# A change to a kernel

A Trainium2 kernel in raw Bass. Each change is traced through the code before it is run; then its result is given, and at the end why.

## The inputs

From the reference program:

~~~python
kernel_name = 'mk_decoder_postln_d1_seqx_r2_bb03a1'
~~~

The reference program's inputs, by name, type and shape:

~~~text
x: float32 [4, 1024, 512]
ctx_1024: float32 [4, 1024, 512]
mask_Bx1xSxS2_ik1: int32 [4, 1, 1024, 1024]
L0_attn_Wq: float32 [512, 512]
L0_attn_bq: float32 [512]
L0_attn_Wk: float32 [512, 512]
L0_attn_bk: float32 [512]
L0_attn_Wv: float32 [512, 512]
L0_attn_bv: float32 [512]
L0_attn_Wf: float32 [512, 512]
L0_attn_bf: float32 [512]
L0_ffn_w_gate: float32 [1536, 512]
L0_ffn_w_up: float32 [1536, 512]
L0_ffn_w_down: float32 [512, 1536]
~~~

## The kernel

This version passes the check below. Parts that the changes do not touch are left out, as marked.

~~~python
from contextlib import ExitStack
import numpy as np
import concourse.bass as bass
from concourse import mybir
F32 = mybir.dt.float32
F16 = mybir.dt.float16
BF16 = mybir.dt.bfloat16
I32 = mybir.dt.int32
I16 = mybir.dt.int16
U16 = mybir.dt.uint16
ALU = mybir.AluOpType
ACT = mybir.ActivationFunctionType
AX = mybir.AxisListType
RMAX = bass.bass_isa.ReduceOp.max
ds = bass.ds
P = 128
B, S, D = 4, 1024, 512
H, HD = 16, 32
F = 1536
T = B * S
KT = D // P
FT = F // P
ST = S // P
GT = 512
NG = T // GT
TG = GT // P
# ... lines 27 to 29 left out
BIG = 32768.0
SM = float(1.0 / np.sqrt(HD))
# ... lines 32 to 47 left out
    def sem(self, name):
        self.sems.append(self.nc.alloc_semaphore(name=name))
        return self.sems[-1]
def make_identities(nc, kit):
# ... lines 52 to 55 left out
    made = kit.sem("id_made")
    with nc.Block() as block:
        @block.gpsimd
        def _(pool):
# ... lines 60 to 62 left out
            for t, v in (("idf", 1.0), ("idh", 1.0), ("idbig", BIG)):
                nc.gpsimd.affine_select(out=c[t][:], in_=c[t][:], compare_op=ALU.not_equal, fill=v, base=0,
                                        pattern=[[-1, P]], channel_multiplier=1).then_inc(made, 1)
            pool.wait_ge(made, 6)
    return c
def token_group(x, g):
    return x[ds(g * GT, GT), :].rearrange("(t p) n -> p t n", p=P)
# ... lines 70 to 72 left out
        self.turned, self.hi_done, self.lo_done = kit.sem(f"{name}_turned"), kit.sem(f"{name}_hi"), kit.sem(f"{name}_lo")
# ... lines 74 to 91 left out
WT = 9
ORDER = "o0 u0 c0 o1 c1 o2 m0 u1 c2 o3 w0 c3 o4 m1 u2 o5 w1 x0 o6 m2 u3 x1 o7 w2 x2 o8 m3 x3 o9 w3 o10 o11 w4".split()
AHEAD = {0: "m0", 1: "w0", 2: "m1", 3: "w1", 4: "m2", 5: "w2", 6: "m3", 7: "w3", 9: "w4"}
def preparation_phase(nc, c, x, Wq, bq, Wk, bk, Wv, bv, qk_dram, v_dram, context, k2_dram, v2_dram,
# ... lines 96 to 98 left out
    NW = 3
    with ExitStack() as ctx:
        kit = Kit(nc, ctx)
        sb, sem = kit.sb, kit.sem
# ... lines 103 to 107 left out
        xs = [sb(f"xs{v}", [P, TG, D], F32) for v in range(2)]
# ... lines 109 to 113 left out
        cs = [sb(f"cs{v}", [P, TG, D], F32) for v in range(2)]
# ... lines 115 to 117 left out
        m32 = [sb(f"m32_{j}", [P, S], I32)[:] for j in range(2)] + [flat(w32[1], I32)[:, j * S:(j + 1) * S] for j in range(2)]
# ... lines 119 to 128 left out
        tr = Turner(kit, "prep", c)
# ... lines 130 to 132 left out
        w_in, wsplit, x_in = [sem(f"w_in{j}") for j in range(3)], sem("w_split"), [sem(f"x_in{v}") for v in range(2)]
        b_in, b_all, one = sem("b_in"), sem("b_all"), sem("ones_set")
        summed, y_done, h_done, l_done = sem("summed"), sem("y_done"), sem("h_done"), sem("l_done")
        q_out, k_out, v_out = sem("q_out"), sem("k_out"), sem("v_out")
        c_in, uh_done, ul_done = [sem(f"c_in{v}") for v in range(2)], sem("uh_done"), sem("ul_done")
        c_out, u_out = sem("c_out"), sem("u_out")
        m_in, mb_out, nk_out = [sem(f"m_in{j}") for j in range(TG)], [sem(f"mb_out{j}") for j in range(TG)], sem("nk_out")
        m_made, m_turned, m_copied = sem("m_made"), sem("m_turned"), sem("m_copied")
        g_in, g_out = [sem(f"g_in{j}") for j in range(NW)], [sem(f"g_out{j}") for j in range(NW)]
        g_steps, g_quant, g_turned, g_hi, g_lo = (sem(f"g_{n}") for n in ("steps", "quant", "turned", "hi_done", "lo_done"))
# ... lines 143 to 147 left out
        def x_bank(g, d):
            return g * (2 * KT) + 2 * KT + d
        def weight_tile(v, n):
            k = n + 5 * v
            return k if k < WT else None
        with nc.Block() as block:
# ... lines 154 to 160 stand in the diff
                    sp.dma_start(w[k % NW][:], src).then_inc(g_in[k % NW], 16)
                def rows(dram, i):
                    return dram[ds(i * H, H)].rearrange("h p t w -> p h (t w)")
                for k in range(KT):
                    sp.dma_start(w32[0][:, k], Wq[k * P:(k + 1) * P, :]).then_inc(w_in[0], 16)
                sp.dma_start(xs[0][:], token_group(x, 0)).then_inc(x_in[0], 16)
                for k in range(KT):
                    sp.dma_start(w32[1][:, k], Wk[k * P:(k + 1) * P, :]).then_inc(w_in[1], 16)
                sp.dma_start(xs[1][:], token_group(x, 1)).then_inc(x_in[1], 16)
                for k in range(KT):
                    sp.dma_start(w32[2][:, k], Wv[k * P:(k + 1) * P, :]).then_inc(w_in[2], 16)
                for v in range(2):
                    sp.dma_start(cs[v][:], token_group(context, v)).then_inc(c_in[v], 16)
                for j in range(2):
                    load_mask(j, j)
                for k in range(NW):
                    load_weight(0, k)
# ... lines 178 to 188 stand in the diff
                                sp.wait_ge(l_done, g * NO + n + 1 + 4)
                                for j in range(2):
                                    sp.dma_start(qk_dram[n // 4 * 2 + j][i, :, v * GT:(v + 1) * GT].rearrange("(k p) t -> p k t", p=P),
                                                 qk[:, n // 4, j]).then_inc((q_out, k_out)[n // 4], 16)
                            if kind == "o" and n == NO - 1 and v == 1:
                                sp.wait_ge(l_done, g * NO + NO + 4)
                                sp.dma_start(rows(v_dram, i), v65[:].rearrange("p h t w -> p h (t w)")).then_inc(v_out, 16)
                            if kind == "u" and n == TG - 1:
# ... lines 197 to 203 stand in the diff
                                    sp.dma_start(k2_dram[j][i, :, v * GT:(v + 1) * GT].rearrange("(k p) t -> p k t", p=P),
                                                 src[:]).then_inc(c_out, 16)
# ... lines 206 to 212 stand in the diff
                                    sp.dma_start(nm_dram[i, :, v * GT:(v + 1) * GT].rearrange("(k p) q -> p k q", p=P),
                                                 nk[:].rearrange("p k t q -> p k (t q)")).then_inc(nk_out, 16)
# ... lines 215 to 225 stand in the diff
                sp.wait_ge(nk_out, 16 * NG)
                for s in (v_out, u_out):
# ... lines 228 to 246 stand in the diff
                        for e in ORDER:
                            kind, n = e[0], int(e[1:])
                            if kind == "o":
# ... lines 250 to 259 left out
                                             for a, b in ((xh[v], wh[2]), (xh[v], wl[2]), (xl[v], wh[2]))]
                                split_matmuls(nc, acc[n % 4][:], terms).then_inc(summed, 1)
# ... lines 262 to 268 stand in the diff
                                pe.wait_ge(m_made, (g * TG + n) * 2 + 2)
                                pe.wait_ge(m_copied, g * TG + n)
                                for k in range(ST):
                                    mm = nc.tensor.transpose(mask_t[:, k, :], nq[n][:, k * P:(k + 1) * P], c["idh"][:])
                                mm.then_inc(m_turned, 1)
                            if kind == "w" and weight_tile(v, n) is not None:
                                k = weight_tile(v, n)
                                pe.wait_ge(g_quant, i * WT + k + 1)
                                pe.wait_ge(g_lo, i * WT + k)
# ... lines 278 to 283 stand in the diff
                    for s in range(4):
                        act.dma_start(bias[s * HD:(s + 1) * HD, j, :],
# ... lines 286 to 290 left out
                for d in range(KT):
# ... lines 292 to 298 stand in the diff
                            kind, n = e[0], int(e[1:])
                            if kind == "o" and n < 8:
                                act.wait_ge(summed, g * NO + n + 1)
                                act.wait_ge(l_done, g * NO + max(n + 1, 4))
                                nc.scalar.activation(y32[:, n % 4], acc[n % 4][:], ACT.Identity, scale=1.0 / WSCALE,
                                                     bias=bias[:, n // 4, n % 4:n % 4 + 1]).then_inc(y_done, 1)
                            if kind == "u":
                                act.wait_ge(c_in[v], i * 16 + 16)
                                if n == 0 and v == 0:
                                    act.wait_ge(u_out, i * 16)
                                nc.scalar.copy(u65[:, :, v * TG + n, 0:HD], by_head(cs[v][:, n])).then_inc(uh_done, 1)
                            if kind == "c":
# ... lines 311 to 317 stand in the diff
                                if n == 0:
                                    act.wait_ge(nk_out, g * 16)
                                nc.scalar.copy(nk[:, :, n, :], mask_t[:]).then_inc(m_copied, 1)
                            if kind == "w" and weight_tile(v, n) is not None:
                                k = weight_tile(v, n)
# ... lines 323 to 328 stand in the diff
                dve.sem_inc(l_done, 4)
                tr.prime(dve)
                def split_projection(j):
                    src = w32[j]
                    dve.wait_ge(w_in[j], 16 * KT)
                    nc.vector.tensor_scalar(src[:], src[:], WSCALE, None, ALU.mult).then_inc(one, 1)
# ... lines 335 to 343 left out
                def quantise(i, k):
                    n = i * WT + k
                    dve.wait_ge(g_in[k % NW], i * 48 + (k // NW * 16 + 16))
                    dve.wait_ge(g_quant, n)
                    nc.vector.tensor_reduce(wscale[:], blocks(w[k % NW]), AX.X, ALU.max, apply_absolute_value=True).then_inc(g_steps, 1)
                    dve.wait_ge(g_steps, n * 5 + 1)
                    nc.vector.tensor_scalar(wscale[:], wscale[:], 1.0 / 7.0, 1e-12, ALU.mult, ALU.max).then_inc(g_steps, 1)
# ... lines 351 to 353 left out
                    nc.vector.tensor_tensor(blocks(wr), blocks(w[k % NW]), spread(winv), ALU.mult).then_inc(g_steps, 1)
# ... lines 355 to 357 left out
                    nc.vector.tensor_tensor(blocks(wq[k % NW]), blocks(wr), spread(wscale), ALU.mult).then_inc(g_quant, 1)
                def mask_inputs(g, v, n):
                    if n == 0:
                        dve.wait_ge(wsplit, 3)
                    dve.wait_ge(m_in[n], g * 16 + 16)
                    dve.wait_ge(mb_out[n], g * 16)
                    dve.wait_ge(m_turned, g * TG)
                    nc.vector.tensor_scalar(mb[n], m32[n], 0.0, -BIG * BIG, ALU.is_equal, ALU.mult).then_inc(m_made, 1)
                    nc.vector.tensor_scalar(nq[n], m32[n], 0.0, -BIG, ALU.is_equal, ALU.mult).then_inc(m_made, 1)
# ... lines 367 to 370 left out
                for d in range(KT):
# ... lines 372 to 378 stand in the diff
                            kind, n = e[0], int(e[1:])
                            if kind == "o":
# ... lines 381 to 390 left out
                                else:
# ... lines 392 to 396 left out
                                    nc.vector.scalar_tensor_tensor(out=y32[:, tt], in0=acc[n % 4][:], scalar=1.0 / WSCALE, in1=bvb[:],
                                                                   op0=ALU.mult, op1=ALU.add).then_inc(y_done, 1)
                                    dve.wait_ge(y_done, g * NO + n + 5)
                                    if v == 0:
                                        dve.wait_ge(v_out, i * 16)
# ... lines 402 to 419 stand in the diff
                            kind, n = e[0], int(e[1:])
                            if kind == "o":
# ... lines 422 to 429 left out
                            if kind == "u":
# ... lines 431 to 436 stand in the diff
BIG_FIRST = (7, 0, 6, 1, 5, 2, 4, 3), (0, 7, 1, 6, 2, 5, 3, 4)
SCALE = 2
HB = 4
NI = B * H // HB
# ... lines 441 to 443 left out
def attention_phase(nc, c, name, causal, q_dram, k_dram, v_dram, out_dram, mb_dram=None, nm_dram=None, place_dram=None, kept=None, spare=None):
    with ExitStack() as ctx:
        kit = Kit(nc, ctx)
        SLEAD, ELEAD, NPP = 19, 6, 4
        NPR = PAIR * NPP
        PW = PAIR * S
        sem = lambda n: kit.sem(f"{name}_{n}")
        sb = lambda n, s, d: kit.sb(f"{name}_{n}", s, d)
        qa = [sb(f"qa{j}", [P, S], F16) for j in range(NQK)]
        ka = [sb(f"ka{j}", [P, S], F16) for j in range(NQK)]
        kx = [sb(f"kx{j}", [2 * HD, GT], F16) for j in range(0 if causal else NQK)]
# ... lines 455 to 467 left out
        qk_in = [sem(f"qk_in{j}") for j in range(NQK)]
# ... lines 469 to 475 left out
        pv_done = sem("pv_done")
# ... lines 477 to 483 stand in the diff
            slopes = sb("slopes", [P, H], F32)
            ramp = [sb(f"ramp{j}", [P, S], F32) for j in range(2)]
            tri = [sb(f"tri{j}", [P, P], F16) for j in range(2)]
            SW = S + ST
            place = sb("place", [H, S], F16)
            at_q, own, slope = sb("at_q", [H, S], F32), sb("own", [P, H], F32), sb("slope", [P, 1], F32)
            placed, place_out, place_in = sem("placed"), sem("place_out"), [sem(f"place_in{j}") for j in range(NQK)]
# ... lines 491 to 496 stand in the diff
            mb_in, nm_in = [sem(f"mb_in{j}") for j in range(ST)], [sem(f"nm_in{j}") for j in range(ST)]
        def key_range(n, qt):
            if not causal:
# ... lines 500 to 522 left out
        KR = 3 * HD + (2 if causal else 1)
# ... lines 524 to 553 left out
        def lows_by(u, vector):
            if vector:
                return sum(on_vector(m) for m in range(u + 1))
            return sum(lows_of(m) is not None for m in range(u + 1)) + (lows_of(u) is None)
        LV, LG = lows_by(HB * UH - 1, True), sum(lows_of(m) is not None for m in range(HB * UH))
        def within(last, u):
            return not last or u < HB * UH
# ... lines 561 to 573 stand in the diff
                def load_max(i, n):
                    sp.wait_ge(row_made, i * HB + n + 1)
                    sp.dma_start(qa[n % NQK][3 * HD:3 * HD + 1, :].rearrange("o (a c) -> o a c", a=ST),
                                 mrow[n % NQK][:]).then_inc(mrow_in[n % NQK], 16)
                def load_place(i, n):
                    slot = (i * HB + n) % H
                    sp.dma_start(qa[n % NQK][3 * HD + 1:3 * HD + 2, :], place_dram[ds(slot, 1), :]).then_inc(place_in[n % NQK], 16)
                def load_strip(i, n):
                    slot = (i * HB + n) % H
                    sp.dma_start(strip[n % NQK][:], strips[:].rearrange("p n w -> p (n w)")[:, ds(slot * SW, SW)]).then_inc(strip_in[n % NQK], 16)
                def store(i):
                    sp.wait_ge(o_scaled, i * HB + HB + 1)
                    columns = ds(i % (H // HB) * (HB * HD), HB * HD)
# ... lines 587 to 591 left out
                def load_mb(b, qt):
                    sp.dma_start(mb[qt], mb_dram[ds(b * S + qt * P, P), :]).then_inc(mb_in[qt], 16)
                def load_nm(b, kt):
                    sp.dma_start(nm[kt], nm_dram.rearrange("b k q -> (b k) q")[ds(b * S + kt * P, P), :]).then_inc(nm_in[kt], 16)
                def step(i, t, last, next_batch=None, first=False):
# ... lines 597 to 611 left out
                    if next_batch is not None:
# ... lines 613 to 620 left out
                        if t == HB * UH - 1:
# ... lines 622 to 656 stand in the diff
                for t in range(HB * UH):
                    step(NB - 1, t, False, None if causal else 1)
                with sp.Fori(1, B - 1) as b:
                    with sp.Fori(0, NB - 1) as g:
# ... lines 661 to 671 left out
                for j in range(NQK):
                    sp.wait_ge(qk_in[j], QKS * (NI + 1))
                    sp.wait_ge(v_in[j], 16 * (NI + 1 if j < NQK - 1 else NI))
                    if causal:
                        sp.wait_ge(strip_in[j], 16 * (NI + 1))
                        sp.wait_ge(place_in[j], 16 * (NI + 1))
            @block.tensor
            def _(pe):
                def scores(i, u):
                    n, at, qt = rows_of(u)
                    j, slot = n % NQK, u
# ... lines 683 to 696 left out
                def turn_max(i, n, cc, last=False):
                    pe.wait_ge(taken, i * (HB * UH) + (min(n + 1, HB) if last else n + 1) * UH + 2)
                    pe.wait_ge(expd, i * CS + cc + 1)
                    nc.tensor.transpose(stp[cc % 2][0:ST, 0:P], qmax[n % 2][:], c["idf"][:]).then_inc(chunked, 1)
# ... lines 701 to 703 left out
                def late_max(i, u, last):
                    if u % UH == TURN and within(last, u):
                        turn_max(i, u // UH + 1, turn_before(u), last)
                def key_scores(i, u):
                    n, at, kt = keys_of(u)
                    j = n % NQK
                    if at == 0:
# ... lines 711 to 716 stand in the diff
                    for q0, q1 in chunks(n, kt):
                        pe.wait_ge(expd, i * CS + cc + 1)
                        w, out = q1 - q0, stp[cc % 2]
                        lhs = ka[j][0:KR, kt * P:(kt + 1) * P]
                        diag = causal and q0 <= kt * P < q1
                        mm = nc.tensor.matmul(out[:, 0:w], lhs, qa[j][0:KR, q0:q1], start=True, stop=causal)
                        if diag:
                            d = kt * P - q0
                            mm = nc.tensor.matmul(out[:, d:d + P], c["idbig"][:], tri[n % 2][:], start=False, stop=True, skip_group_check=True)
                        if not causal:
                            mm = nc.tensor.matmul(out[:, 0:w], c["idbig"][:], nm[kt][:, q0:q1], start=False, stop=True)
                        mm.then_inc(chunked, 1)
                        cc += 1
                def values(i, u):
                    n, at, kt = keys_of(u)
                    if at == 0:
                        pe.wait_ge(v_in[n % NQK], i * 16 + 16)
                        pe.wait_ge(o_read, (i * HB + n) * 2 + 2)
                    pe.wait_ge(expd, i * CS + chunks_by(u) + 2)
                    if on_vector(u):
                        pe.wait_ge(lo_v, i * LV + lows_by(u, True))
                    else:
                        pe.wait_ge(lo_g, i * LG + lows_by(u, False))
                    a, z = query_range(n, kt)
                    j, b = spot(u)
                    high, rest = high_of(u), plo[j][:, b:b + width(u)]
                    for qt in range(a // P, z // P):
                        q = slice(qt * P - a, qt * P - a + P)
                        out = ob[qt // 4]
                        first = at == 0 and qt % 4 == 0
                        last_kt = at == max(keys_of(n * UH + k)[1] for k in range(UH)
                                            if query_range(n, keys_of(n * UH + k)[2])[0] <= qt * P < query_range(n, keys_of(n * UH + k)[2])[1])
                        nc.tensor.matmul(out[:, qt % 4, :], high[:, q], vh[n % NQK][:, kt, :], start=first, stop=False, skip_group_check=True)
                        mm = nc.tensor.matmul(out[:, qt % 4, 0:HD + 1], rest[:, q], vh[n % NQK][:, kt, 0:HD + 1],
# ... lines 751 to 767 stand in the diff
                    if within(last, t + ELEAD):
                        key_scores(i, t + ELEAD)
                    values(i, t)
                steps(pe, prologue, step)
# ... lines 772 to 777 stand in the diff
                    if causal and at == 0:
                        act.wait_ge(strip_in[n % NQK], (i + n // NQK + 1) * 16)
# ... lines 780 to 782 left out
                    for q0, q1 in chunks(n, kt):
                        act.wait_ge(chunked, i * CS + cc + 1)
                        bias = strip[n % NQK][:, S + kt:S + kt + 1] if causal else 0.0
                        nc.scalar.activation(p32[j][:, b + q0 - a:b + q1 - a], stp[cc % 2][:, 0:q1 - q0], ACT.Exp,
                                             bias=bias, scale=SM).then_inc(expd, 1)
                        cc += 1
                def max_row(i, n, cc):
                    act.wait_ge(chunked, i * CS + cc + 1)
                    act.wait_ge(mrow_in[n % NQK], (i + n // NQK) * 16)
                    nc.scalar.mul(mrow[n % NQK][:], stp[cc % 2][0:ST, 0:P], -1.0 / BIG).then_inc(expd, 1)
                    act.wait_ge(expd, i * CS + cc + 3)
                    act.sem_inc(row_made, 1)
                def late_max(i, u, last):
                    if u % UH == TURN and within(last, u):
# ... lines 797 to 802 stand in the diff
                def scale_tile(i, n, qt):
# ... lines 804 to 809 left out
                    scaled = nc.scalar.activation(ost[:, qt, m * HD:(m + 1) * HD], osum[n % 2][:, qt, :], ACT.Copy, scale=rden[n % 2][:, qt:qt + 1])
                    if qt == ST - 1:
                        scaled.then_inc(o_scaled, 1)
                def step(i, t, last):
# ... lines 814 to 819 stand in the diff
                            if n is not None:
# ... lines 821 to 835 left out
            def _(dve):
                dve.sem_inc(taken, 2)
# ... lines 838 to 854 stand in the diff
                    k0, k1 = key_range(n, qt)
                    w = k1 - k0
                    done = i * (HB * UH) + slot
# ... lines 858 to 861 left out
                    if causal:
                        if at == 0:
                            dve.wait_ge(strip_in[n % NQK], (i + n // NQK + 1) * 16)
                        bias = strip[n % NQK][:, S - w:S] if n % 2 == 0 else strip[n % NQK][:, 0:w]
                    else:
                        if n % HB == 0:
                            dve.wait_ge(mb_in[qt], (i + n // HB) // (H // HB) * 16 + 16)
# ... lines 869 to 875 left out
                def low(i, u):
                    n, at, kt = keys_of(u)
# ... lines 878 to 891 left out
                def scale(i, n):
# ... lines 893 to 900 left out
                    nc.vector.tensor_tensor(ost[:, :, m * HD:(m + 1) * HD], osum[n % 2][:],
                                            rden[n % 2][:].unsqueeze(2).to_broadcast([P, ST, HD]), ALU.mult).then_inc(o_scaled, 1)
# ... lines 903 to 908 stand in the diff
                        gather(i, n)
                    ahead(i, t + SLEAD, last)
                    if within(last, t + ELEAD - 3):
                        low(i, t + ELEAD - 3)
                    n = to_finish(i, t, SCALE if causal else 0)
                    if n is not None:
                        scale(i, n)
                steps(dve, prologue, step)
                gather(NI - 1, HB - 1)
                scale(NI - 1, HB - 1)
# ... lines 919 to 940 stand in the diff
                    pool.wait_ge(expd, i * CS + chunks_by(u) + 2)
                    j, a, z = lows_of(u)
                    high = p32[j][:, a:z].bitcast(BF16).rearrange("p (q h) -> p q h", h=2)[:, :, 1]
# ... lines 944 to 950 stand in the diff
                def step(i, t, last):
                    if within(last, t + ELEAD - 1):
                        low(i, t + ELEAD - 1)
                steps(pool, prologue, step)
class Norm:
# ... lines 956 to 974 left out
    def scale(self, nc, dve, n, j, out, r):
# ... lines 976 to 979 left out
def projection_phase(nc, c, attn, x, Wf, bf, x1_dram, q_dram):
    NT, NS, LATE = NG * TG, 3, 2
    with ExitStack() as ctx:
# ... lines 983 to 987 left out
        at = [kit.sb(f"at{v}", [P, TG, D], F32) for v in range(2)]
        xs = [kit.sb(f"px{v}", [P, TG, D], F32) for v in range(2)]
# ... lines 990 to 995 left out
        tr = Turner(kit, "proj", c)
# ... lines 997 to 999 left out
        a_in, x_in = [kit.sem(f"pa_in{v}") for v in range(2)], [kit.sem(f"px_in{v}") for v in range(2)]
# ... lines 1001 to 1005 left out
        def place(n):
# ... lines 1007 to 1152 left out
def second_norm_phase(nc, x1_dram, x2, xmax, loads):
    TQ, NR, NS = 2, 5, 3
# ... lines 1155 to 1233 left out
        turned = [kit.ps(f"{name}_t{j}", [P, P]) for j in range(len(of))]
# ... lines 1235 to 1259 left out
def gate_phase(nc, c, x2, spare, x2_dram, scale, inverse, wts, y_dram, x_dram, gmax, loads):
    NY = 3
# ... lines 1262 to 1264 left out
        part = lambda j: spare[:, j * (KT * GT // 2):(j + 1) * (KT * GT // 2)].bitcast(F16).rearrange("p (k t) -> p k t", t=GT)
# ... lines 1266 to 1269 left out
        tr = Turner(kit, "gate", c)
# ... lines 1271 to 1363 left out
def up_phase(nc, x_dram, scale, wts, gate_dram, sg, isg, hunit, y_dram, res, h_dram, ymax, hmax):
    NT, NR, NY, NW, LATE = NG * FT, 4, 3, 7, 3
# ... lines 1366 to 1376 left out
        x_in = [kit.sem(f"v_x_in{v}") for v in range(2)]
        g_in = [kit.sem(f"v_g_in{j}") for j in range(NW)]
        y_out, h_out = [kit.sem(f"v_y_out{j}") for j in range(NY)], [kit.sem(f"v_h_out{j}") for j in range(NW)]
        ready, summed, evicted, ymaxed = (kit.sem(f"v_{n}") for n in ("ready", "summed", "evicted", "ymaxed"))
# ... lines 1381 to 1505 left out
def product_phase(nc, h_dram, y_dram, res, ish, isu, o_dram, omax):
# ... lines 1507 to 1514 left out
    NT = len(tiles)
# ... lines 1516 to 1523 left out
        ready, added, prod, maxed, done, stood = (kit.sem(f"j_{n}") for n in ("ready", "added", "prod", "maxed", "done", "stood"))
# ... lines 1525 to 1590 left out
        wide, turned = kit.sb("qo_wide", [P, P], F32), kit.ps("qo_t", [P, P])
# ... lines 1592 to 1626 left out
        x_in = [kit.sem(f"d_x_in{j}") for j in range(2)]
        f_out = [kit.sem(f"d_out{j}") for j in range(2)]
        ready, rounded, hi_done, lo_done, summed, added, normed = (kit.sem(f"d_{n}") for n in (
            "ready", "rounded", "hi", "lo", "summed", "added", "normed"))
# ... lines 1631 to 1729 left out
        pmax, scale, inverse = ({n: kit.sb(f"{k}_{n}", [P, 1], F32) for n in names} for k in ("pmax", "scale", "inverse"))
# ... lines 1731 to 1754 left out
    context = context.rearrange("b s d -> (b s) d")
    mask = mask.rearrange("b o q k -> (b o q) k")
# ... lines 1757 to 1765 left out
    place_dram = scratch("scr_place", [H, S], F16)
# ... lines 1767 to 1792 left out
~~~

## The check

Each version is built for the chip and then run in the instruction-level simulator with its race detector on. The run must end, and the outputs must be finite and agree with the reference within bounds. A version can fail by a data race, a semaphore race, a deadlock, NaN or inf, wrong values, a read of memory that it has not written, or a refusal by the build. The simulator fills memory that was never written with NaN and refuses most reads of bytes that still belong to an earlier tile. The race detector takes semaphore waits and drains, with what follows from them, as order. Queue order serves between TensorE's matmuls and transposes, except in the row-tile case below; on another engine it does not order a compute instruction's write after an earlier compute instruction's read, whatever the distance. It also counts as data races, when nothing orders them, two engines on one PSUM bank and 32-partition quadrant, reads included; two matmuls from different row tiles of one tiling mode into one bank and quadrant; and two Pool instructions in which different Q7 cores both read or both write the same 16 partitions, the cores being counted from each operand's start partition. A wait on an engine's compute instruction covers its earlier compute instructions. Most reads of SBUF or PSUM bytes last written under another tensor's name are refused, padding included.

## Change 1, to the kernel above

~~~diff
--- before.py
+++ after.py
@@ -154,7 +154,7 @@
             @block.sync
             def _(sp):
                 def load_mask(t, j):
-                    sp.dma_start(m32[j], mask[ds(t % (B * ST) * P, P), :]).then_inc(m_in[j], 16)
+                    sp.dma_start(m32[j], mask[ds(t * P, P), :]).then_inc(m_in[j], 16)
                 def load_weight(i, k):
                     m, r = k // 3, k % 3
                     src = mlp[m][ds(i * (3 * P) + r * P, P), :] if m < 2 else mlp[m][ds(i * P, P), r * D:(r + 1) * D]
@@ -178,11 +178,12 @@
                 sp.wait_ge(wsplit, 2)
                 for j in range(2, TG):
                     load_mask(j, j)
-                with sp.Fori(0, NG // 2) as i:
+                def groups(i, last):
                     for v in range(2):
                         g = i * 2 + v
-                        sp.wait_ge(tr.turned, x_bank(g - 1, KT))
-                        sp.dma_start(xs[v][:], token_group(x, (g + 2) % NG)).then_inc(x_in[v], 16)
+                        if not last:
+                            sp.wait_ge(tr.turned, x_bank(g - 1, KT))
+                            sp.dma_start(xs[v][:], token_group(x, g + 2)).then_inc(x_in[v], 16)
                         for e in ORDER:
                             kind, n = e[0], int(e[1:])
                             if kind == "o" and n in (3, 7):
@@ -197,7 +198,8 @@
                                 sp.wait_ge(ul_done, g * TG + TG)
                                 if v == 1:
                                     sp.dma_start(rows(v2_dram, i), u65[:].rearrange("p h t w -> p h (t w)")).then_inc(u_out, 16)
-                                sp.dma_start(cs[v][:], token_group(context, (g + 2) % NG)).then_inc(c_in[v], 16)
+                                if not last:
+                                    sp.dma_start(cs[v][:], token_group(context, g + 2)).then_inc(c_in[v], 16)
                             if kind == "c" and n == KT - 1:
                                 sp.wait_ge(tr.lo_done, ctx_bank(g, KT) + 2)
                                 for j, src in enumerate((ch, cl)):
@@ -206,7 +208,8 @@
                             if kind == "m":
                                 t = g * TG + n
                                 sp.wait_ge(m_made, t * 2 + 2)
-                                load_mask(t + TG, n)
+                                if not (last and v == 1):
+                                    load_mask(t + TG, n)
                                 sp.dma_start(mb_dram[ds(t * P, P), :], mb[n]).then_inc(mb_out[n], 16)
                                 if n == TG - 1:
                                     sp.wait_ge(m_copied, t + 1)
@@ -215,11 +218,15 @@
                             if kind == "w" and weight_tile(v, n) is not None:
                                 k = weight_tile(v, n)
                                 sp.wait_ge(g_quant, i * WT + k + 1)
-                                load_weight((i + (k + NW) // WT) % (NG // 2), (k + NW) % WT)
+                                if not last or k + NW < WT:
+                                    load_weight(i + (k + NW) // WT, (k + NW) % WT)
                                 sp.wait_ge(g_lo, i * WT + k + 1)
                                 for j, src in enumerate((gh, gl)):
                                     sp.dma_start(w_dram[j][ds(i * 3 + (k // 3 * FT + k % 3), 1)].rearrange("o p n -> (o p) n"),
                                                  src[k % NW].rearrange("p k q -> p (k q)")).then_inc(g_out[k % NW], 16)
+                with sp.Fori(0, NG // 2 - 1) as i:
+                    groups(i, False)
+                groups(NG // 2 - 1, True)
                 sp.wait_ge(q_out, 32 * NG)
                 sp.wait_ge(k_out, 32 * NG)
                 sp.wait_ge(c_out, 32 * NG)
@@ -228,19 +235,19 @@
                     sp.wait_ge(s, 16 * (NG // 2))
                 for n in range(TG):
                     sp.wait_ge(mb_out[n], 16 * NG)
-                    sp.wait_ge(m_in[n], 16 * (NG + 1))
+                    sp.wait_ge(m_in[n], 16 * NG)
                 for v in range(2):
-                    sp.wait_ge(x_in[v], 16 * (NG // 2 + 1))
-                    sp.wait_ge(c_in[v], 16 * (NG // 2 + 1))
+                    sp.wait_ge(x_in[v], 16 * (NG // 2))
+                    sp.wait_ge(c_in[v], 16 * (NG // 2))
                 for j in range(NW):
                     sp.wait_ge(g_out[j], 32 * FT)
-                    sp.wait_ge(g_in[j], 16 * (FT + 1))
+                    sp.wait_ge(g_in[j], 16 * FT)
             @block.tensor
             def _(pe):
                 pe.wait_ge(x_in[0], 16)
                 for d in range(KT):
                     tr.turn(nc, pe, d, d, xs[0])
-                with pe.Fori(0, NG // 2) as i:
+                def groups(i, last):
                     for v in range(2):
                         g = i * 2 + v
                         pe.wait_ge(tr.lo_done, x_bank(g - 1, KT) + 2)
@@ -262,7 +269,7 @@
                             if kind == "c":
                                 pe.wait_ge(c_in[v], i * 16 + 16)
                                 tr.turn(nc, pe, ctx_bank(g, n), n, cs[v])
-                            if kind == "x":
+                            if kind == "x" and not (last and v == 1):
                                 pe.wait_ge(x_in[1 - v], (i + v) * 16 + 16)
                                 tr.turn(nc, pe, x_bank(g, n), n, xs[1 - v])
                             if kind == "m":
@@ -278,6 +285,9 @@
                                 for d in range(KT):
                                     mm = nc.tensor.transpose(w_t[:, d, :], wq[k % NW][:, d * P:(d + 1) * P], c["idf"][:])
                                 mm.then_inc(g_turned, 1)
+                with pe.Fori(0, NG // 2 - 1) as i:
+                    groups(i, False)
+                groups(NG // 2 - 1, True)
             @block.scalar
             def _(act):
                 for j, b in enumerate((bq, bk)):
@@ -292,7 +302,7 @@
                     tr.hi(nc, act, d, d, xh[0])
                 act.wait_ge(b_in, 16 * 10)
                 act.wait_ge(wsplit, 1)
-                with act.Fori(0, NG // 2) as i:
+                def groups(i, last):
                     for v in range(2):
                         g = i * 2 + v
                         for e in ORDER:
@@ -311,7 +321,7 @@
                                 if n == 0:
                                     act.wait_ge(c_out, g * 32)
                                 tr.hi(nc, act, ctx_bank(g, n), n, ch)
-                            if kind == "x":
+                            if kind == "x" and not (last and v == 1):
                                 tr.hi(nc, act, x_bank(g, n), n, xh[1 - v])
                             if kind == "m":
                                 act.wait_ge(m_turned, g * TG + n + 1)
@@ -323,6 +333,9 @@
                                 act.wait_ge(g_turned, i * WT + k + 1)
                                 act.wait_ge(g_out[k % NW], i * 96 + k // 3 * 32)
                                 nc.scalar.mul(gh[k % NW], w_t[:], FSCALE).then_inc(g_hi, 1)
+                with act.Fori(0, NG // 2 - 1) as i:
+                    groups(i, False)
+                groups(NG // 2 - 1, True)
             @block.vector
             def _(dve):
                 dve.sem_inc(y_done, 4)
@@ -372,7 +385,7 @@
                     tr.lo(nc, dve, d, d, xh[0], xl[0])
                 split_projection(1)
                 split_projection(2)
-                with dve.Fori(0, NG // 2) as i:
+                def groups(i, last):
                     for v in range(2):
                         g = i * 2 + v
                         for e in ORDER:
@@ -402,18 +415,21 @@
                                     nc.vector.tensor_copy(v65[:, :, v * TG + tt, 0:HD], by_head(y32[:, tt])).then_inc(h_done, 1)
                             if kind == "c":
                                 tr.lo(nc, dve, ctx_bank(g, n), n, ch, cl)
-                            if kind == "x":
+                            if kind == "x" and not (last and v == 1):
                                 tr.lo(nc, dve, x_bank(g, n), n, xh[1 - v], xl[1 - v])
                             if kind == "w" and weight_tile(v, n) is not None:
                                 k = weight_tile(v, n)
                                 dve.wait_ge(g_hi, i * WT + k + 1)
                                 nc.vector.scalar_tensor_tensor(out=gl[k % NW], in0=w_t[:], scalar=FSCALE, in1=gh[k % NW],
                                                                op0=ALU.mult, op1=ALU.subtract).then_inc(g_lo, 1)
+                with dve.Fori(0, NG // 2 - 1) as i:
+                    groups(i, False)
+                groups(NG // 2 - 1, True)
             @block.gpsimd
             def _(pool):
                 pool.wait_ge(b_in, 16 * 10)
                 nc.gpsimd.partition_broadcast(bvb[:], bvr[:]).then_inc(b_all, 1)
-                with pool.Fori(0, NG // 2) as i:
+                def groups(i, last):
                     for v in range(2):
                         g = i * 2 + v
                         for e in ORDER:
@@ -431,6 +447,9 @@
                                 pool.wait_ge(uh_done, g * TG + n + 1)
                                 nc.gpsimd.tensor_tensor(u65[:, :, v * TG + n, HD + 1:VW], by_head(cs[v][:, n]),
                                                         u65[:, :, v * TG + n, 0:HD], ALU.subtract).then_inc(ul_done, 1)
+                with pool.Fori(0, NG // 2 - 1) as i:
+                    groups(i, False)
+                groups(NG // 2 - 1, True)
 NQK = 4
 UH = ST
 INPUT = tuple(range(ST))
@@ -477,7 +496,7 @@
         o_read = sem("o_read")
         o_recip, o_half, o_scaled = sem("o_recip"), sem("o_half"), sem("o_scaled")
         o_out = sem("o_out")
-        ready = sem("ready")
+        ready, ready_late = sem("ready"), sem("ready_late")
         stood = sem("stood")
         if causal:
             kc = sb("kc", [P, ST], F32)
@@ -491,6 +510,11 @@
             strips = sb("strips", [P, H, SW], F32)
             strip = [sb(f"strip{j}", [P, SW], F32) for j in range(NQK)]
             made, strip_made, strip_in = sem("made"), sem("strip_made"), [sem(f"strip_in{j}") for j in range(NQK)]
+            slopes_made, ramp_made, at_made, kc_made, tri_made, columns_made, place_made, strip_late = (sem(n) for n in (
+                "slopes_made", "ramp_made", "at_made", "kc_made", "tri_made", "columns_made", "place_made", "strip_late"))
+            BY_POOL, BY_ACT = tuple(range(NQK, 9)), tuple(range(9, 13))
+            IN_HEADS = {0: (13, 14), 1: (15, 0), 2: (1, 2), 3: (3,)}
+            LATE_STRIPS = len(BY_ACT) + sum(len(v) for v in IN_HEADS.values())
         else:
             mb = [spare[:, j * (S // 2):(j + 1) * (S // 2)].bitcast(BF16) for j in range(ST)]
             nm = [spare[:, (ST + j) * (S // 2):(ST + j + 1) * (S // 2)].bitcast(F16) for j in range(ST)]
@@ -561,13 +585,15 @@
         with nc.Block() as block:
             @block.sync
             def _(sp):
-                def load_head(i, n):
+                def load_head(i, n, keys=True):
                     j, row = n % NQK, (i * HB + n) % (B * H) * HD
                     for dst, src, part in ((qa, q_dram[0], 0), (qa, q_dram[0], 1), (qa, q_dram[1], 2),
                                            (ka, k_dram[0], 0), (ka, k_dram[1], 1), (ka, k_dram[0], 2)):
+                        if dst is ka and not keys:
+                            continue
                         sp.dma_start(dst[j][part * HD:(part + 1) * HD, :],
                                      src.rearrange("b r t -> (b r) t")[ds(row, HD), :]).then_inc(qk_in[j], 16)
-                    if not causal:
+                    if not causal and keys:
                         sp.dma_start(kx[j][HD:2 * HD, :], k_dram[0].rearrange("b r t -> (b r) t")[ds(row, HD), GT:S]).then_inc(qk_in[j], 16)
                 def load_values(i, n):
                     sp.dma_start(vh[n % NQK][:], v_dram[ds((i * HB + n) % (B * H), 1)].rearrange("o p t w -> (o p) t w")).then_inc(v_in[n % NQK], 16)
@@ -622,35 +648,36 @@
                             for q in range(t + ELEAD - 2 - 3 * UH, UH):
                                 sp.wait_ge(chunked, i * CS + chunks_by(3 * UH + q))
                                 load_nm(next_batch, q)
-                sp.wait_ge(ready, NQK)
-                for n in range(NQK):
-                    load_head(0, n)
-                    if n < NQK - 1:
-                        load_values(0, n)
-                    if n == 0 and not causal:
-                        for q in range(UH):
-                            load_mb(0, q)
-                if not causal:
+                load_head(0, 0, keys=False)
+                if causal:
+                    load_head(0, 1)
+                    load_values(0, 0)
+                    sp.wait_ge(place_made, 1)
+                    for n in range(NQK):
+                        sp.dma_start(qa[n][3 * HD + 1:3 * HD + 2, :], place[n:n + 1, :]).then_inc(place_in[n], 16)
+                    sp.dma_start(place_dram, place[:]).then_inc(place_out, 16)
+                else:
+                    for q in range(UH):
+                        load_mb(0, q)
+                    load_head(0, 1)
+                    load_values(0, 0)
                     for q in range(UH):
                         load_nm(0, q)
-                if causal:
-                    sp.wait_ge(ready, NQK + H)
-                    for n in range(NQK):
-                        sp.wait_ge(strip_made, n + 1)
-                        load_strip(0, n)
-                if causal:
-                    sp.wait_ge(placed, 3)
-                    sp.dma_start(place_dram, place[:]).then_inc(place_out, 16)
-                    sp.wait_ge(place_out, 16)
-                    for n in range(NQK):
-                        load_place(0, n)
+                load_head(0, 2)
+                load_values(0, 1)
                 load_max(0, 0)
+                load_head(0, 3)
+                load_values(0, 2)
                 load_max(0, 1)
                 if causal:
-                    sp.wait_ge(strip_made, H)
+                    sp.wait_ge(place_out, 16)
+                    sp.wait_ge(strip_made, len(BY_POOL))
+                    sp.wait_ge(columns_made, 2)
                 NB = H // HB
                 for t in range(HB * UH):
                     step(0, t, False, first=True)
+                if causal:
+                    sp.wait_ge(strip_late, LATE_STRIPS)
                 with sp.Fori(1, NB - 1) as i:
                     for t in range(HB * UH):
                         step(i, t, False)
@@ -711,6 +738,8 @@
                         pe.wait_ge(mrow_in[j], (i + n // NQK + 1) * 16)
                         if causal:
                             pe.wait_ge(place_in[j], (i + n // NQK + 1) * 16)
+                    if at == 0 and isinstance(i, int) and i == 0:
+                        pe.wait_ge(ready if n < 2 else ready_late, n % 2 + 1)
                     if not causal and n % HB == 0:
                         pe.wait_ge(nm_in[kt], (i + n // HB) // (H // HB) * 16 + 16)
                     cc = chunks_before(u)
@@ -751,17 +780,17 @@
                                               start=False, stop=last_kt, skip_group_check=True)
                     mm.then_inc(pv_done, 1)
                     return mm
-                if causal:
-                    pe.wait_ge(made, 10 + H)
-                pe.wait_ge(ready, NQK)
                 def prologue():
                     for u in range(SLEAD):
                         ahead(0, u, False)
                         if u == UH + 1:
                             turn_max(0, 0, 0)
-                    for u in range(ELEAD):
-                        late_max(0, u, False)
-                        key_scores(0, u)
+                        k = u - (SLEAD - ELEAD)
+                        if k == 0 and causal:
+                            pe.wait_ge(tri_made, 2)
+                        if k >= 0:
+                            late_max(0, k, False)
+                            key_scores(0, k)
                 def step(i, t, last):
                     ahead(i, t + SLEAD, last)
                     late_max(i, t + ELEAD, last)
@@ -772,6 +801,24 @@
             @block.scalar
             def _(act):
                 act.sem_inc(expd, 2)
+                for src, part in ((k_dram[0], 0), (k_dram[1], 1), (k_dram[0], 2)):
+                    act.dma_start(ka[0][part * HD:(part + 1) * HD, :], src.rearrange("b r t -> (b r) t")[0:HD, :]).then_inc(qk_in[0], 16)
+                if not causal:
+                    act.dma_start(kx[0][HD:2 * HD, :], k_dram[0].rearrange("b r t -> (b r) t")[0:HD, GT:S]).then_inc(qk_in[0], 16)
+                def make_strip(out, slot):
+                    return nc.scalar.activation(out, ramp[slot % 2][:], ACT.Copy, scale=slopes[:, slot:slot + 1])
+                if causal:
+                    act.wait_ge(slopes_made, H)
+                    act.wait_ge(ramp_made, 1)
+                    make_strip(strip[0][:, 0:S], 0).then_inc(strip_in[0], 16)
+                    act.wait_ge(at_made, 1)
+                    act.wait_ge(placed, 3)
+                    nc.scalar.activation(place[:], at_q[:], ACT.Copy, scale=slope[0:H, :]).then_inc(place_made, 1)
+                    act.wait_ge(ramp_made, 2)
+                    for n in range(1, NQK):
+                        make_strip(strip[n][:, 0:S], n).then_inc(strip_in[n], 16)
+                    for n in BY_ACT:
+                        make_strip(strips[:, n, 0:S], n).then_inc(strip_late, 1)
                 def exps(i, u):
                     n, at, kt = keys_of(u)
                     act.wait_ge(pv_done, i * (HB * UH) + u - NPR + 1 + PRIME)
@@ -797,6 +844,8 @@
                         max_row(i, u // UH + 1, turn_before(u))
                 def prologue():
                     max_row(0, 0, 0)
+                    if causal:
+                        act.wait_ge(columns_made, 2 + NQK)
                     for u in range(ELEAD):
                         late_max(0, u, False)
                         exps(0, u)
@@ -814,6 +863,9 @@
                     late_max(i, t + ELEAD, last)
                     if within(last, t + ELEAD):
                         exps(i, t + ELEAD)
+                    if causal and isinstance(i, int) and i == 0 and t % UH in (3, 6):
+                        for slot in IN_HEADS[t // UH][t % UH // 6:t % UH // 6 + 1]:
+                            make_strip(strips[:, slot, 0:S], slot).then_inc(strip_late, 1)
                     if not causal:
                         for k in SCALED:
                             n = to_finish(i, t, k)
@@ -838,17 +890,28 @@
                 dve.sem_inc(pv_done, PRIME)
                 dve.sem_inc(o_scaled, 1)
                 dve.sem_inc(o_read, 2)
-                for j in range(NQK):
-                    nc.vector.memset(ka[j][3 * HD:KR, :], BIG).then_inc(ready, 1)
                 if causal:
-                    dve.wait_ge(made, 10 + H)
                     for n in range(H):
-                        nc.vector.tensor_scalar(strips[:, n, S:SW], kc[:], slopes[:, n:n + 1], SM, ALU.mult, ALU.mult).then_inc(ready, 1)
+                        step_up = 24.0 ** (-(n // 2 + 1) / (H // 2)) / SM
+                        nc.vector.memset(slopes[:, n:n + 1], step_up if n % 2 == 0 else -step_up).then_inc(slopes_made, 1)
+                    dve.wait_ge(slopes_made, H)
                     nc.vector.tensor_tensor(own[:], slopes[:], c["idf"][:, 0:H], ALU.mult).then_inc(placed, 1)
                     dve.wait_ge(placed, 1)
                     nc.vector.tensor_reduce(slope[:], own[:], AX.X, ALU.add).then_inc(placed, 1)
                     dve.wait_ge(placed, 2)
-                    nc.vector.tensor_scalar(place[:], at_q[:], slope[0:H, :], -1.0 / BIG, ALU.mult, ALU.mult).then_inc(placed, 1)
+                    nc.vector.tensor_scalar(slope[:], slope[:], -1.0 / BIG, None, ALU.mult).then_inc(placed, 1)
+                for j in range(2):
+                    nc.vector.memset(ka[j][3 * HD:KR, :], BIG).then_inc(ready, 1)
+                def bias_columns():
+                    dve.wait_ge(kc_made, 1)
+                    columns = strips[:, :, S:SW]
+                    nc.vector.tensor_tensor(columns, kc[:].unsqueeze(1).to_broadcast([P, H, ST]),
+                                            slopes[:].unsqueeze(2).to_broadcast([P, H, ST]), ALU.mult).then_inc(columns_made, 1)
+                    dve.wait_ge(columns_made, 1)
+                    nc.vector.tensor_scalar(columns, columns, SM, None, ALU.mult).then_inc(columns_made, 1)
+                    dve.wait_ge(columns_made, 2)
+                    for n in range(NQK):
+                        nc.vector.tensor_copy(strip[n][:, S:SW], strips[:, n, S:SW]).then_inc(columns_made, 1)
                 def maxima(i, u):
                     n, at, qt = rows_of(u)
                     slot = u
@@ -903,6 +966,8 @@
                 def prologue():
                     for u in range(SLEAD):
                         ahead(0, u, False)
+                        if causal and u == 5:
+                            bias_columns()
                 def step(i, t, last):
                     n = to_finish(i, t, 0)
                     if n is not None:
@@ -919,22 +984,25 @@
             @block.gpsimd
             def _(pool):
                 if causal:
-                    nc.gpsimd.iota(kc[:], pattern=[[P, ST]], base=-S // 2, channel_multiplier=1, allow_small_or_imprecise_dtypes=True).then_inc(made, 1)
-                    nc.gpsimd.iota(at_q[:], pattern=[[1, S]], base=-S // 2, channel_multiplier=0, allow_small_or_imprecise_dtypes=True).then_inc(made, 1)
-                    for n in range(H):
-                        s = 24.0 ** (-(n // 2 + 1) / (H // 2)) / SM
-                        nc.gpsimd.memset(slopes[:, n:n + 1], s if n % 2 == 0 else -s).then_inc(made, 1)
-                    for j in range(2):
-                        nc.gpsimd.memset(tri[j][:], 0.0).then_inc(made, 1)
+                    def ramp_of(j, sign):
                         nc.gpsimd.iota(ramp[j][:], pattern=[[1, S]], base=(P - S, 0)[j], channel_multiplier=-1,
                                        allow_small_or_imprecise_dtypes=True).then_inc(made, 1)
-                    pool.wait_ge(made, 6 + H)
+                        pool.wait_ge(made, j + 1)
+                        nc.gpsimd.affine_select(out=ramp[j][:], in_=ramp[j][:], compare_op=ALU.is_ge, fill=sign * 4.5e9,
+                                                base=sign * (P - S, 0)[j], pattern=[[sign, S]], channel_multiplier=-sign).then_inc(ramp_made, 1)
+                    ramp_of(0, -1)
+                    nc.gpsimd.iota(at_q[:], pattern=[[1, S]], base=-S // 2, channel_multiplier=0, allow_small_or_imprecise_dtypes=True).then_inc(at_made, 1)
+                    ramp_of(1, 1)
+                    nc.gpsimd.iota(kc[:], pattern=[[P, ST]], base=-S // 2, channel_multiplier=1, allow_small_or_imprecise_dtypes=True).then_inc(kc_made, 1)
                     for j, sign in enumerate((-1, 1)):
-                        nc.gpsimd.affine_select(out=ramp[j][:], in_=ramp[j][:], compare_op=ALU.is_ge, fill=sign * 4.5e9,
-                                                base=sign * (P - S, 0)[j], pattern=[[sign, S]], channel_multiplier=-sign).then_inc(made, 1)
+                        nc.gpsimd.memset(tri[j][:], 0.0).then_inc(made, 1)
+                        pool.wait_ge(made, j + 3)
                         nc.gpsimd.affine_select(out=tri[j][:], in_=tri[j][:], compare_op=ALU.is_ge, fill=-BIG,
-                                                base=0, pattern=[[-sign, P]], channel_multiplier=sign).then_inc(made, 1)
-                    pool.wait_ge(made, 10 + H)
+                                                base=0, pattern=[[-sign, P]], channel_multiplier=sign).then_inc(tri_made, 1)
+                    pool.wait_ge(tri_made, 2)
+                for j in range(2, NQK):
+                    nc.gpsimd.memset(ka[j][3 * HD:KR, :], BIG).then_inc(ready_late, 1)
+                pool.wait_ge(ready_late, 2)
                 def low(i, u):
                     if lows_of(u) is None:
                         return
@@ -944,7 +1012,9 @@
                     nc.gpsimd.tensor_tensor(plo[j][:, a:z], p32[j][:, a:z], high, ALU.subtract).then_inc(lo_g, 1)
                 def prologue():
                     if causal:
-                        for n in range(H):
+                        pool.wait_ge(slopes_made, H)
+                        pool.wait_ge(ramp_made, 2)
+                        for n in BY_POOL:
                             nc.gpsimd.tensor_scalar(strips[:, n, 0:S], ramp[n % 2][:], slopes[:, n:n + 1], 1.0, ALU.mult, ALU.mult).then_inc(strip_made, 1)
                     for u in range(ELEAD - 1):
                         low(0, u)
~~~

### Trace

1. Hunks in order.
- Preparation: each engine's `Fori(0, NG // 2)` becomes `Fori(0, 3)` plus a last call `groups(3, True)`. Loads that wrapped (x, context, mask, weights) and the last x turns (`tr.turn`, `tr.hi`, `tr.lo`) are dropped. Final waits on `m_in`, `x_in`, `c_in`, `g_in` shrink.
- Attention semaphores: `ready_late`, `slopes_made`, `ramp_made`, `at_made`, `kc_made`, `tri_made`, `columns_made`, `place_made`, `strip_late`.
- SP: head 0 loads q only, first place rows come from `place`, first strips are no longer loaded, and loads are reordered.
- PE: `ready` waits move into `key_scores`, and the prologue interleaves `ahead` with `key_scores`.
- ACT: loads `ka[0]`, makes `strip[0..3]`, `place` and late `strips`.
- DVE: makes `slopes`, `slope`, `ka[0..1]` rows and bias columns.
- Pool: ramps, `tri`, `ka[2..3]` rows and strips 4..8.

2. Preparation x counts. `x_in[v]` has one initial load plus i=0,1,2, so 64, matching `16 * (NG // 2)`. The last token group loaded is 5+2=7. PE at i=0, v=0 waits `x_in[1]` for 16; at i=2, v=1 it waits `x_in[0]` for (2+1)*16+16=64; at i=3, v=0 it waits `x_in[1]` for 64. All are supplied. At v=1, last, the turns into banks 64..67 are skipped on PE, ACT and DVE by the same condition. Context banks of g=7 come before them, since `c0..c3` precede `x0` in `ORDER`, so the turner counters have no gap. Group 7 starts on x_bank(6), which v=0 of the last call turns. Closed.

3. Context: 2 initial loads plus three per v give 64 each; the last reader waits 3*16+16=64. Mask: per n, one initial load plus g=0..6 gives 128; the g=7 reader waits 7*16+16=128. The highest tile is 27+4=31, the last of 32. Weights: 3 initial, 27 in i=0..2 and 6 in the last call, total 36, so 12 per slot and 192, equal to `16 * FT`. `quantise` at i=3, k=8 waits 144+48=192. At i=2, k=6 the load is (3, 0). All agree.

4. Head 0's `qa[0]` and `ka[0]` now come from two queues. SP gives `qk_in[0]` three increments, ACT three (causal) or four. The sum equals a full `load_head`, and a waiter needs the full count. Rows are `[0:HD]`, the same as row 0 in `load_head`; `kx[0]` has the same source slice. The end count `QKS * (NI + 1)` is unchanged. The memsets cover partitions 96.., the DMAs 0..95, so there is no shared byte.

5. Do removed waits lose order? Previously PE waited `ready` before everything. Now `key_scores` waits `ready` 1 for head 0, 2 for head 1, and `ready_late` 1 and 2 for heads 2 and 3. Each is incremented by one engine in order. DVE's primes of `pv_done` and `o_read` stand before its memsets. PE's first `pv_done` increment is in `values`, after head 0's `ready` wait, so the prime precedes it. The guard depends on `i` being the integer 0; `steps` is left out, but SP peels `step(0, t, False, first=True)` explicitly.

6. Slopes and place. DVE memsets 16 columns and waits `slopes_made` 16; then own, reduce and scale run with `placed` 1, 2, 3. ACT waits `placed` 3 and `at_made` 1, then writes `place`. The factor -1/32768 is a power of two, so moving it changes no meaningful rounding. SP waits `place_made` before reading rows n and storing to DRAM. `place_out` 16 precedes later `load_place` calls. `Copy` with a per-partition scale is a form already used in `scale_tile`.

7. Strips: who writes each before its reader? ACT writes `strip[0..3][:, 0:S]` and adds 16 to `strip_in`; DVE `maxima` waits 16. Columns S..SW: DVE at u=5 writes `strips` columns with `columns_made` 1, 2, then four copies reach 6. ACT waits 2+NQK=6 before `exps`. The next DMA into `strip[0]` follows the release by head 0's reads, and ACT's exps stand behind the 6. So copy before DMA is ordered.

8. Strip slots: Pool makes 4..8 (5 of them), and SP waits `strip_made` 5. `step(0, ...)` loads heads 4..7. ACT makes 9..12 early and 13, 14, 15, 0, 1, 2, 3 at t=3, 6, 11, 14, 19, 22, 27. That is 4+7=11=`LATE_STRIPS`. SP waits 11 after its step 0. Can ACT at t=27 need SP from i=1? It has done `exps(0, 33)`, head 4, whose strip, place and max loads belong to SP's step 0. No cycle appears in the printed lines.

9. PE prologue: is there a cycle from putting `key_scores(0, k)` after `ahead(0, 13+k)`? `turn_max(0, 1, ...)` needs `taken` 18, thus units to 15. The steady `step` has `ahead(t+19)` then `late_max(t+6)`, the same distance 13, so the prologue has the steady order. The `expd` wait for k=0 needs ACT's `max_row`, which precedes the columns wait; DVE reaches columns after unit 5. `mrow_in[0]` comes from SP after `load_head(0, 2)`, with no wait on later PE work. `load_head(0, 3)` follows `row_made` 1, and head 3 is first scored at unit 24, in step 5. `load_max(0, 1)` waits for `row_made` 2, for which heads 0 to 2 suffice. Non-causal masks are loaded before `load_max`.

10. Pool: `made` goes 1, 2 for ramps and 3, 4 for `tri`, each waited before its in-place select. The memset of `ka[2][96:98]` starts at partition 96, so core 0 writes partitions core 6 wrote in full-height work. `pool.wait_ge(tri_made, 2)` stands before and `pool.wait_ge(ready_late, 2)` after. The Trainium skill's GPSIMD page says consecutive Pool instructions are no barrier between cores; here both sides have a semaphore wait. PE reads `tri` after `tri_made` 2, before any `key_scores`.

11. Operands: the columns product uses broadcast SBUF inputs in matching `[P, H, ST]` shapes, legal on VectorE. ACT adds 16 to `strip_in` from a compute instruction. The Trainium skill gives increments of 1 for compute semaphores, but `sem_inc(l_done, 4)` shows larger counts are used; the total is what waiters need. DMA increments come only after those waits passed, so no wait has two candidates. No new tile is allocated, and nine semaphores are added.

12. Forecast: no fault follows from the printed lines. The riskiest new access is DVE's copy of bias columns into `strip[n]`, closed by `act.wait_ge(columns_made, 2 + NQK)`. What stays open is the unprinted `steps` and the wait distances inside SP's `step`. A pass is expected.

Verdict before the run: it passes the check (chance of passing: 77 in 100).

### Result

The version passed the check. It also gave the right result on a Trainium2 chip.

## Why change 1 passed

A near version failed with a data race:

~~~text
RaceCondition: Serialization hazard (Pool instruction with Q7 core 6 writing SBUF partitions 96-111 then Pool instruction with Q7 core 0 writing SBUF partitions 96-111): the earlier instruction is Pool instruction #154 and engine Pool is only synchronized with Pool instructions through #153 when the current instruction issues; two Q7 cores both reading, or both writing, the same 16 SBUF partitions at the same time can corrupt data and hang the Pool engine (seen on trn2 hardware). Make the Pool engine wait for the earlier instruction's completion before it issues the current one.
Earlier instruction:
[cut]
~~~

From that version to this one:

~~~diff
--- before.py
+++ after.py
@@ -1000,6 +1000,8 @@
                         nc.gpsimd.affine_select(out=tri[j][:], in_=tri[j][:], compare_op=ALU.is_ge, fill=-BIG,
                                                 base=0, pattern=[[-sign, P]], channel_multiplier=sign).then_inc(tri_made, 1)
+                    pool.wait_ge(tri_made, 2)
                 for j in range(2, NQK):
                     nc.gpsimd.memset(ka[j][3 * HD:KR, :], BIG).then_inc(ready_late, 1)
+                pool.wait_ge(ready_late, 2)
                 def low(i, u):
                     if lows_of(u) is None:
~~~

The easiest place to break was Pool's own stream. The change moves the `ka` row fills for heads 2 and 3 to Pool: `nc.gpsimd.memset(ka[j][3 * HD:KR, :], BIG)`. The operand starts at partition 96, so Q7 core 0 writes there. The `affine_select` into `tri[1]` just before it covers all partitions from 0, so core 6 writes 96-111.

`pool.wait_ge(tri_made, 2)` orders the two. After the fills, `pool.wait_ge(ready_late, 2)` orders core 0's writes before the full-height work that follows, first the `strips` products in the causal case.

The near version lacks both waits. Its message says core 6 wrote 96-111 in instruction #154, then core 0 wrote the same partitions, with Pool synchronized only through #153. The pair is the last `tri` select and the first `ka` fill: `pool.wait_ge(made, j + 3)` covers the `tri` memset but not the select after it. The second wait alone missing is not run.

The rule comes from the check and the message. The Trainium skill's GPSIMD page adds that consecutive Pool instructions are no barrier between cores. In the version before the change all these fills were on VectorE (`nc.vector.memset`), so Pool had no operand starting at 96 here.

The preparation counts also hold: 64 for `x_in` and `c_in`, 128 for `m_in`, 192 for `g_in`.

The trace in hindsight. The forecast was right. Step 10 decided it: it saw core 0 meeting partitions that core 6 wrote, and closed both sides with the two waits whose absence made the near version fail. Step 12 ranked the bias-column copies as riskier; those are ordered by `act.wait_ge(columns_made, 2 + NQK)`, that is 6.

Steps 5, 7, 8 and 9 rest partly on the left-out `steps` and on unprinted lines of `step`; the pass settles those doubts for the simulator. Step 11 argued from `sem_inc(l_done, 4)`, which is not an increment attached to a compute instruction, so it supports the 16 on `make_strip` weakly. The pass and the correct chip run show that this form works here.

To carry over. When a fill of a few high partitions moves to Pool, count the Q7 cores from that operand's start partition and check for a completion wait or a drain both before and after it, wherever full-height Pool instructions are its neighbours.
